# A change to a kernel

A Trainium2 kernel in raw Bass. Each change is traced through the code before it is run; then its result is given, and at the end why.

## The inputs

From the reference program:

~~~python
kernel_name = 'mk_vit_tower_cls_d2_tok_img1024_r4_51289d'
~~~

The reference program's inputs, by name, type and shape:

~~~text
x: float32 [4, 1, 512, 256]
cls_tok: float32 [1, 1, 256]
L0_tok_w_qkv: float32 [768, 256]
L0_tok_b_qkv: float32 [768]
L0_tok_w_out: float32 [256, 256]
L0_tok_b_out: float32 [256]
L0_attn_wq_w: float32 [256, 256]
L0_attn_wq_b: float32 [256]
L0_attn_wk_w: float32 [256, 256]
L0_attn_wk_b: float32 [256]
L0_attn_wv_w: float32 [256, 256]
L0_attn_wv_b: float32 [256]
L0_attn_wo_w: float32 [256, 256]
L0_attn_wo_b: float32 [256]
L0_ffn_moe_router: float32 [256, 8]
L0_ffn_moe_w13: float32 [8, 256, 1024]
L0_ffn_moe_w2: float32 [8, 512, 256]
L1_attn_Wq: float32 [256, 256]
L1_attn_bq: float32 [256]
L1_attn_Wk: float32 [256, 256]
L1_attn_bk: float32 [256]
L1_attn_Wv: float32 [256, 256]
L1_attn_bv: float32 [256]
L1_attn_Wo: float32 [256, 256]
L1_attn_bo: float32 [256]
L1_ffn_gate_wi: float32 [256, 1024]
L1_ffn_gate_bi: float32 [1024]
L1_ffn_gate_wo: float32 [1024, 256]
L1_ffn_gate_bo: float32 [256]
L1_ffn_exp_wi: float32 [8, 256, 1024]
L1_ffn_exp_bi: float32 [8, 1024]
L1_ffn_exp_wo: float32 [8, 1024, 256]
L1_ffn_exp_bo: float32 [8, 256]
~~~

## The kernel

This version passes the check below. Parts that the changes do not touch are left out, as marked.

~~~python
from contextlib import ExitStack, contextmanager
from itertools import groupby
import numpy as np
import concourse.bass as bass
from concourse import mybir
F32 = mybir.dt.float32
BF16 = mybir.dt.bfloat16
U32 = mybir.dt.uint32
I32 = mybir.dt.int32
ALU = mybir.AluOpType
ACT = mybir.ActivationFunctionType
AX_X = mybir.AxisListType.X
P = 128
B = 4
S = 512
D = 256
DC = D // P
NH = 16
HD = D // NH
NQ = S // P
NT = B * NQ
G = 4
HG = NH // G
STRIP = 32
SPLIT = 3
Q_ORDER = (2, 1, 0, 0, 0, 1)
K_ORDER = (0, 0, 0, 1, 2, 1)
PARTS = len(Q_ORDER)
NLOADS = len(list(groupby(Q_ORDER))) + len(list(groupby(K_ORDER))) + 1
E = 8
EPS = 1e-5
MASKED = -1e30
TAKEN = -3e38
K_TOP = 32
# ... lines 35 to 45 left out
EARLY = 3
FINISH_AFTER = 4
class Chip:
# ... lines 49 to 61 left out
        for dst, src in pairs:
            eng.dma_start(dst, src).then_inc(self.fetched, 16)
        self.fetches += len(pairs)
    def sbuf(self, stack, name, shape, dt):
        return stack.enter_context(self.nc.sbuf_tensor(name, shape, dt))
    def psum(self, stack, name, shape, dt=F32):
        return stack.enter_context(self.nc.psum_tensor(name, shape, dt))
    def sem(self, stack, name):
        sem = self.nc.alloc_semaphore(name)
        if stack is not self.stack:
            self.stage_sems.append(sem)
        return sem
def constants(c):
    nc = c.nc
    c.ident = c.sbuf(c.stack, "ident", [P, P], F32)
    c.ident_bf = c.sbuf(c.stack, "ident_bf", [P, P], BF16)
    c.mask_qk = c.sbuf(c.stack, "mask_qk", [P, P], BF16)
    c.mask_kq = c.sbuf(c.stack, "mask_kq", [P, P], BF16)
    c.pick_cls = c.sbuf(c.stack, "pick_cls", [B, B, P], F32)
    c.before = c.sbuf(c.stack, "before", [P, P], BF16)
# ... lines 82 to 88 left out
    with c.stage() as st:
        filled = c.sem(st, "const_filled")
        with nc.Block() as block:
            @block.gpsimd
            def _(pool):
# ... lines 94 to 104 left out
                pool.affine_select(out=c.mask_kq[:, :], in_=c.mask_kq[:, :], compare_op=ALU.is_ge, fill=MASKED,
                                   base=0, pattern=[[1, P]], channel_multiplier=-1).then_inc(filled, 1)
# ... lines 107 to 111 left out
                pool.memset(c.before[:, :], 1.0).then_inc(filled, 1)
# ... lines 113 to 118 left out
                pool.iota(c.steps[:, :], pattern=[[P, NT + 1]], base=0, channel_multiplier=0,
                          allow_small_or_imprecise_dtypes=True).then_inc(filled, 1)
                pool.wait_ge(filled, 17)
                pool.affine_select(out=c.before[:, :], in_=c.before[:, :], compare_op=ALU.is_gt, fill=0.0,
                                   base=0, pattern=[[1, P]], channel_multiplier=-1).then_inc(filled, 1)
                pool.affine_select(out=c.valid[:, NT:NT + 1], in_=c.valid[:, NT:NT + 1], compare_op=ALU.is_ge,
                                   fill=0.0, base=B - 1, pattern=[[0, 1]], channel_multiplier=-1).then_inc(filled, 1)
                pool.wait_ge(filled, 19)
def load_step(sp, c, b, g, q, k, v, loaded):
    heads = slice(g * HG, g * HG + HG)
    for dst, parts, order in ((q, c.qd[b], Q_ORDER), (k, c.kd[k.shape[2]][b], K_ORDER)):
        at = 0
        for part, run in groupby(order):
            n = len(list(run))
            src = parts[part:part + 1, :, heads, :]
            if n > 1:
                src = src.broadcast_to([n, HD, HG, dst.shape[2]])
# ... lines 136 to 145 stand in the diff
        hi = c.sbuf(st, f"{tag}_hi", [P, 4, S + 1], BF16)
        mid = c.sbuf(st, f"{tag}_mid", [P, 4, S + 1], BF16)
# ... lines 148 to 153 stand in the diff
            plain = c.sbuf(st, f"{tag}_plain", [P, 2, S], F32)
        ps = c.psum(st, f"{tag}_ps", [P, 2, S])
        ps_rot = c.psum(st, f"{tag}_ps_rot", [P, 2, S])
        ps_v = c.psum(st, f"{tag}_ps_v", [P, 2, S])
        ps_c = c.psum(st, f"{tag}_ps_c", [P, 2, S])
# ... lines 159 to 165 left out
        rest_ok = c.sem(st, f"{tag}_rest_ok")
        mid_ok = c.sem(st, f"{tag}_mid_ok")
        lo_ok = c.sem(st, f"{tag}_lo_ok")
        stored = [c.sem(st, f"{tag}_stored{i}") for i in range(4)]
# ... lines 170 to 175 stand in the diff
        block = st.enter_context(nc.Block())
        def span(k):
            return slice(0 if cls and k // 2 == 1 else 1, S + 1)
        @block.sync
        def _(sp):
            for i in range(4):
                sp.sem_inc(stored[i], 16)
            for b in range(B):
                for k in range(4):
                    which, gg = k // 2, k % 2
                    dst = (c.qd, c.kd[S + 1 if cls else S])[which]
                    for part, (tile, ok, free) in enumerate(((hi, hi_ok, 0), (mid, mid_ok, 0), (lo, lo_ok, 2))):
                        sp.wait_ge(ok, b * 4 + (k + 1 + free))
# ... lines 189 to 198 stand in the diff
        def _(pe):
            pe.wait_ge(c.fetched, fetched)
            if cls:
# ... lines 202 to 209 left out
            for b in range(B):
                for k in range(4):
                    which, gg = k // 2, k % 2
                    pe.wait_ge(full_ok, b * 4 + (k + 1))
                    for ch in range(DC):
                        mm = pe.matmul(ps[:, k % 2, :], w[:, ch, which * D + gg * P:which * D + gg * P + P],
                                       c.xt[:, ch, b, 1:S + 1], start=ch == 0, stop=ch == DC - 1)
                    if rope:
                        at = (3 + which) * D + gg * P
# ... lines 219 to 228 left out
        def _(dve):
# ... lines 230 to 235 left out
            if cls:
                dve.wait_ge(cls_mm, 1)
                for gg in range(DC):
                    dve.tensor_scalar(kcls[:, gg, :], ps_c[:, 0, gg * B:gg * B + B], qkb[:, gg, 1:2], None,
# ... lines 240 to 245 stand in the diff
                dve.wait_ge(tables, 2)
            per_image = 4 * turns + (2 if cls else 0)
            def split(b, k):
# ... lines 249 to 251 left out
                dve.tensor_tensor(rest[:, k % 2, span(k)], full[:, k % 2, span(k)], hi[:, k, span(k)],
                                  ALU.subtract).then_inc(rest_ok, 1)
                n = b * NQ + k
                dve.wait_ge(v_mm, n + 1)
                dve.tensor_tensor(va[:, bass.ds(n, 1), :, 0:HD].rearrange("p a h d -> p (a h) d"),
                                  ps_v[:, k % 2, 0:D].rearrange("p (h d) -> p h d", d=HD),
                                  vb[:, :].rearrange("p (h d) -> p h d", d=HD), ALU.add).then_inc(v_ok, 1)
            def image(b, before):
                done = 0
                for k in range(4):
# ... lines 262 to 265 left out
                    if cls and which == 1:
                        dve.tensor_copy(full[:, k % 2, 0:1], kcls[:, gg, bass.ds(b, 1)]).then_inc(turn_ok, 1)
                        done += 1
                    if rope:
                        dve.scalar_tensor_tensor(out=plain[:, k % 2, :], in0=ps[:, k % 2, :],
                                                 scalar=qkb[:, gg, which:which + 1], in1=cos[:, which, :],
                                                 op0=ALU.add, op1=ALU.mult).then_inc(turn_ok, 1)
# ... lines 273 to 293 left out
        def _(act):
            def second_part(b, k):
                act.wait_ge(rest_ok, b * 4 + (k + 3))
                act.activation(mid[:, k, span(k)], rest[:, k % 2, span(k)], ACT.Copy).then_inc(mid_ok, 1)
            def image(b, before):
                for k in range(4):
                    act.wait_ge(full_ok, b * 4 + (k + 3))
                    act.wait_ge(stored[k], b * step_stores + 16)
                    act.activation(hi[:, k, span(k)], full[:, k % 2, span(k)], ACT.Copy).then_inc(hi_ok, 1)
                    if k:
                        second_part(b, k - 1)
                    elif before:
                        second_part(b - 1, 3)
            image(0, False)
            with act.Fori(1, B) as b:
                image(b, True)
            second_part(B - 1, 3)
        @block.gpsimd
        def _(pool):
# ... lines 313 to 318 stand in the diff
                    pool.tensor_tensor(lo[:, k, span(k)], rest[:, k % 2, span(k)], mid[:, k, span(k)],
                                       ALU.subtract).then_inc(lo_ok, 1)
def attend(c, tag, causal, clear=False, fetch=()):
    nc = c.nc
    k0 = 1 if causal else 0
    units = NQ * HG
    plan = FIRST_PASS[causal]
    with c.stage() as st:
        qs = [c.sbuf(st, f"{tag}_qs{i}", [P, HG, S], BF16) for i in range(G)]
        ks = [c.sbuf(st, f"{tag}_ks{i}", [P, HG, S + k0], BF16) for i in range(G)]
        vs = [c.sbuf(st, f"{tag}_vs{i}", [P, NQ, P], F32) for i in range(G)]
        et = c.sbuf(st, f"{tag}_et", [P, 2, HG, S], F32)
        pv_rows = c.sbuf(st, f"{tag}_pv_rows", [P, S], F32)
        rowmax = c.sbuf(st, f"{tag}_rowmax", [P, 2, units], F32)
        top = c.sbuf(st, f"{tag}_top", [P, units], F32)
        cls_raw = c.sbuf(st, f"{tag}_cls_raw", [P, units], F32)
# ... lines 335 to 337 left out
        p_cls = c.sbuf(st, f"{tag}_p_cls", [P, 2, units], F32)
        v_cls = c.sbuf(st, f"{tag}_v_cls", [P, B, D], F32)
        cls_part = c.sbuf(st, f"{tag}_cls_part", [P, NQ, HG, HD], F32)
        raw = c.sbuf(st, f"{tag}_raw", [P, NQ, HG, HD], F32)
        den = c.sbuf(st, f"{tag}_den", [P, units], F32)
        rden = c.sbuf(st, f"{tag}_rden", [P, units], F32)
        ps_st = c.psum(st, f"{tag}_ps_st", [P, HG, S])
        ps_s = c.psum(st, f"{tag}_ps_s", [P, 2, S])
        ps_pv = c.psum(st, f"{tag}_ps_pv", [P, S])
# ... lines 347 to 349 left out
        loaded = [c.sem(st, f"{tag}_loaded{i}") for i in range(G)]
        ready = c.sem(st, f"{tag}_ready")
        vcls_mm = c.sem(st, f"{tag}_vcls_mm")
        cls_row = c.sem(st, f"{tag}_cls_row")
        s_mm = c.sem(st, f"{tag}_s_mm")
        max_ok = c.sem(st, f"{tag}_max_ok")
        neg_chain = c.sem(st, f"{tag}_neg_chain")
        fin_chain = c.sem(st, f"{tag}_fin_chain")
        vcls_ok = c.sem(st, f"{tag}_vcls_ok")
        neg_ok = c.sem(st, f"{tag}_neg_ok")
# ... lines 360 to 366 left out
        pv_mm = c.sem(st, f"{tag}_pv_mm")
        pv_out = c.sem(st, f"{tag}_pv_out")
        bt_mm = c.sem(st, f"{tag}_bt_mm")
        fin_ok = c.sem(st, f"{tag}_fin_ok")
        block = st.enter_context(nc.Block())
        def keys(qt):
            return (qt + 1) * P if causal else S
        def q_from(kt):
            return kt * P if causal else 0
        def over_steps(eng, step):
            step(0, 0, False, True, True)
            with eng.Fori(0, B - 1) as b:
                for g in range(1, G + 1):
                    step(b, g, True, True, True)
            for g in range(1, G):
                step(B - 1, g, True, g + 1 < G, g + 2 < G)
# ... lines 383 to 442 left out
            def values(b, g, kt):
                pe.wait_ge(exp_ok, b * (G * 8) + (g * 8 + 2 * kt + 4))
                if kt == 0:
                    pe.wait_ge(fin_ok, b * G + (g + 1))
                for h in range(HG):
                    mm = pe.matmul(ps_pv[h * STRIP:h * STRIP + STRIP, q_from(kt):],
                                   vs[g % G][:, kt, h * STRIP:h * STRIP + STRIP],
                                   et[:, kt % 2, h, q_from(kt):], start=kt == 0, stop=kt == NQ - 1)
                mm.then_inc(pv_mm, 1)
# ... lines 452 to 458 left out
                def scores(n):
                    if more:
                        score_units(b, g + 1, range(ahead[0], ahead[0] + n))
                    ahead[0] += n
# ... lines 463 to 512 left out
            def step(b, g, before, more, more2):
                for kt in range(NQ):
                    act.wait_ge(pv_mm, b * (G * NQ) + (g * NQ + kt + 1))
                    for pr in range(2):
                        act.wait_ge(st_mm, b * (G * 8) + (g * 8 + 2 * kt + pr + 1))
                        act.activation(et[:, kt % 2, 2 * pr:2 * pr + 2, q_from(kt):],
                                       ps_st[:, 2 * pr:2 * pr + 2, q_from(kt):], ACT.Exp).then_inc(exp_ok, 1)
                act.wait_ge(pv_mm, b * (G * NQ) + (g * NQ + NQ + 2))
                act.activation(pv_rows[:, :], ps_pv[:, :], ACT.Copy).then_inc(pv_out, 1)
                if more:
                    neg_copy(b, g + 1)
                if more and causal:
                    cls_exp(b, g + 1)
# ... lines 526 to 533 left out
        def _(dve):
# ... lines 535 to 542 left out
            def negate(b, g):
                base = b * (G * n_neg) + g * n_neg
                dve.wait_ge(max_ok, b * (G * units) + (g * units + units + 2))
                src = rowmax[:, g % 2, :]
                if causal:
                    dve.wait_ge(cls_mm, b * G + (g + 1))
                    dve.tensor_copy(cls_raw[:, :], ps_cls[:, 0:units]).then_inc(neg_chain, 1)
                    dve.wait_ge(neg_chain, base + 1)
                    dve.tensor_tensor(top[:, :], src, cls_raw[:, :], ALU.max).then_inc(neg_chain, 1)
                    dve.wait_ge(neg_chain, base + 2)
                    src = top[:, :]
                dve.tensor_scalar(neg[:, :, 0], src, -1.0, None, ALU.mult).then_inc(neg_chain, 1)
                dve.wait_ge(neg_chain, base + (3 if causal else 1))
                dve.scalar_tensor_tensor(out=neg[:, :, 1], in0=src, scalar=-1.0, in1=neg[:, :, 0],
                                         op0=ALU.mult, op1=ALU.subtract).then_inc(neg_ok, 1)
                if causal:
                    dve.wait_ge(neg_ok, b * G + (g + 2))
                    dve.tensor_tensor(neg_sum[:, :], neg[:, :, 0], neg[:, :, 1], ALU.add).then_inc(neg_chain, 1)
                    dve.wait_ge(neg_chain, base + 4)
                    dve.wait_ge(pcls_ok, b * G + (g + 1))
                    dve.tensor_tensor(cls_score[:, :], cls_raw[:, :], neg_sum[:, :], ALU.add
                                      ).then_inc(sc_ok, 1)
# ... lines 565 to 599 left out
            def step(b, g, before, more, more2):
                if more:
                    maxima(b, g + 1, range(EARLY, EARLY + FINISH_AFTER))
                if before:
                    finish(b, g - 1)
                if more:
                    maxima(b, g + 1, range(EARLY + FINISH_AFTER, units))
                    negate(b, g + 1)
                if more2:
                    maxima(b, g + 2, range(EARLY - 1))
                if more:
                    neg_copy(b, g + 1)
                if more2:
                    maxima(b, g + 2, range(EARLY - 1, EARLY))
            dve.memset(neg[:, :, :], 0.0).then_inc(ready, 1)
            for i in range(2):
                dve.memset(ks[i][PARTS * HD:P, :, :], 1.0).then_inc(ready, 1)
            dve.wait_ge(ready, G + 1)
            dve.sem_inc(max_ok, 2)
            dve.sem_inc(pv_mm, 2)
            dve.sem_inc(fin_ok, 1)
            dve.sem_inc(neg_ok, 1)
            dve.sem_inc(pcls_ok, 1)
            if causal:
                dve.wait_ge(vcls_mm, 1)
                dve.tensor_copy(v_cls[:, :, :], ps_st[:, :, 0:D]).then_inc(vcls_ok, 1)
                dve.tensor_copy(c.ctx[0:B, NT, :], c.vcls[:, :]).then_inc(cls_row, 1)
            maxima(0, 0, range(units))
            negate(0, 0)
            maxima(0, 1, range(EARLY - 1))
            neg_copy(0, 0)
# ... lines 631 to 919 stand in the diff
    tiles = NT + (1 if cls else 0)
    with c.stage() as st:
        wo = c.sbuf(st, f"{tag}_wo", [P, DC, D], F32)
# ... lines 923 to 930 left out
        xn = keep if keep is not None else c.sbuf(st, f"{tag}_xn", [P, n_all, D], F32)
        ps_t = c.psum(st, f"{tag}_ps_t", [P, 2, S])
        ps_o = c.psum(st, f"{tag}_ps_o", [P, 2, S])
        ps_x = c.psum(st, f"{tag}_ps_x", [P, 2, S])
        w_in = c.sem(st, f"{tag}_wo_in")
        t_mm = c.sem(st, f"{tag}_t_mm")
        t_out = c.sem(st, f"{tag}_t_out")
# ... lines 938 to 958 left out
            def turn(n):
                r = rows(n)
                if n >= 2:
                    pe.wait_ge(t_out, n - 1)
                for ch in range(DC):
                    mm = pe.transpose(ps_t[:, n % 2, ch * P:ch * P + r], c.ctx[0:r, n, ch * P:ch * P + P],
                                      c.ident[0:r, 0:r])
                mm.then_inc(t_mm, 1)
# ... lines 967 to 1065 left out
        base = c.sbuf(st, f"{tag}_base", [P, n_all + 1, E], F32)
        begin = c.sbuf(st, f"{tag}_begin", [P, E + 1], F32)
        tiles = c.sbuf(st, f"{tag}_tiles", [P, E], F32)
# ... lines 1069 to 1071 left out
        mine = c.sbuf(st, f"{tag}_mine", [P, 2, n_all, E], F32)
        at = c.sbuf(st, f"{tag}_at", [P, 2, n_all], F32)
# ... lines 1074 to 1155 left out
        rows = c.sbuf(st, f"{tag}_rows", [P, 2, D], F32)
# ... lines 1157 to 1346 left out
        rows = c.sbuf(st, f"{tag}_rows", [P, 2, D], F32)
# ... lines 1348 to 1839 left out
def norm(c, tag, fetch):
    nc = c.nc
    with c.stage() as st:
# ... lines 1843 to 1847 left out
        ps_t = c.psum(st, f"{tag}_ps_xt", [P, 2, S])
# ... lines 1849 to 1854 left out
        t_mm = c.sem(st, f"{tag}_xt_mm")
        t_out = c.sem(st, f"{tag}_xt_out")
# ... lines 1857 to 1876 left out
        def _(pe):
            for n in range(NT + 1):
# ... lines 1879 to 1885 left out
                mm.then_inc(t_mm, 1)
        @block.scalar
        def _(act):
            act.wait_ge(aggr_ok, NT + 1)
            act.wait_ge(eps_ok, 1)
            act.activation(rstd[:, :], mv[:, :, 1], ACT.Sqrt, bias=eps[:, 0:1]).then_inc(std_ok, 1)
            for n in range(NT + 1):
                act.wait_ge(t_mm, n + 1)
                src = ps_t[:, n % 2, 0:DC * P].rearrange("p (c t) -> p c t", c=DC)
                if n < NT:
                    at = 1 + (n % NQ) * P
                    act.activation(c.xt[:, :, n // NQ, at:at + P], src, ACT.Copy).then_inc(t_out, 1)
                else:
                    act.activation(c.xt[:, :, :, 0], src[:, :, 0:B], ACT.Copy).then_inc(t_out, 1)
# ... lines 1900 to 1905 left out
def program(nc, a, out):
    with ExitStack() as stack:
        c = Chip(nc, stack)
        c.qd = nc.dram_tensor("q_parts", [B, SPLIT, HD, NH, S], BF16, kind="Internal").ap()
# ... lines 1910 to 1915 stand in the diff
        c.h = c.sbuf(stack, "h", [P, NT + 1, D], F32)
        c.vcls = c.sbuf(stack, "vcls", [B, D], F32)
        c.row = c.sbuf(stack, "row", [P, 2, NT + 1], U32)
# ... lines 1919 to 1922 left out
        c.ctx = c.sbuf(stack, "ctx", [P, NT + 1, D], F32)
        with ExitStack() as wide:
# ... lines 1925 to 1929 left out
            load_patches(c, a["x_t"], a["cls"], get_tok)
            project(c, "tok", *w_tok, cls=False)
# ... lines 1932 to 1986 left out
    scale = np.float32(2500.0) ** (np.float32(2.0) * np.arange(half, dtype=np.float32) / np.float32(HD))
# ... lines 1988 to 2019 left out
~~~

## The check

Each version is built for the chip and then run in the instruction-level simulator with its race detector on. The run must end, and the outputs must be finite and agree with the reference within bounds. A version can fail by a data race, a semaphore race, a deadlock, NaN or inf, wrong values, a read of memory that it has not written, or a refusal by the build. The simulator fills memory that was never written with NaN and refuses most reads of bytes that still belong to an earlier tile. The race detector takes semaphore waits and drains, with what follows from them, as order. Queue order serves between TensorE's matmuls and transposes, except in the row-tile case below; on another engine it does not order a compute instruction's write after an earlier compute instruction's read, whatever the distance. It also counts as data races, when nothing orders them, two engines on one PSUM bank and 32-partition quadrant, reads included; two matmuls from different row tiles of one tiling mode into one bank and quadrant; and two Pool instructions in which different Q7 cores both read or both write the same 16 partitions, the cores being counted from each operand's start partition. A wait on an engine's compute instruction covers its earlier compute instructions. Most reads of SBUF or PSUM bytes last written under another tensor's name are refused, padding included.

## Change 1, to the kernel above

~~~diff
--- before.py
+++ after.py
@@ -136,10 +136,12 @@
             sp.dma_start(dst[at * HD:(at + n) * HD, :, :], src.rearrange("i d h t -> (i d) h t") if n == 1 else src
                          ).then_inc(loaded, 16)
             at += n
-    sp.dma_start(v[:, :, :], c.vd[b, g]).then_inc(loaded, 16)
+    if v is not None:
+        sp.dma_start(v[:, :, :], c.vd[b, g]).then_inc(loaded, 16)
 def project(c, tag, w, qkb, vb, cls, rope=None):
     nc = c.nc
     turns = 2 if rope else 0
+    by_position = cls and not rope
     with c.stage() as st:
         full = c.sbuf(st, f"{tag}_full", [P, 2, S + 1], F32)
         rest = c.sbuf(st, f"{tag}_rest", [P, 2, S + 1], F32)
@@ -148,6 +150,7 @@
         lo = c.sbuf(st, f"{tag}_lo", [P, 4, S + 1], BF16)
         kcls = c.sbuf(st, f"{tag}_kcls", [P, DC, B], F32)
         va = c.sbuf(st, f"{tag}_va", [P, NT, NH, STRIP], F32)
+        vc = c.sbuf(st, f"{tag}_vc", [B, NH, STRIP], F32)
         if rope:
             cos, sin = rope
             turned = c.sbuf(st, f"{tag}_turned", [P, 2, S], F32)
@@ -170,6 +173,8 @@
         v_mm = c.sem(st, f"{tag}_v_mm")
         v_ok = c.sem(st, f"{tag}_v_ok")
         v_ones = c.sem(st, f"{tag}_v_ones")
+        vc_ones = c.sem(st, f"{tag}_vc_ones")
+        vc_ok = c.sem(st, f"{tag}_vc_ok")
         v_out = c.sem(st, f"{tag}_v_out")
         step_stores = 16 * SPLIT
         fetched = 16 * c.fetches
@@ -189,10 +194,21 @@
                         sp.dma_start(dst[b, part, :, gg * 8:gg * 8 + 8, :].rearrange("d h t -> h d t"),
                                      tile[:, k, span(k)]).then_inc(stored[k], 16)
                 sp.wait_ge(v_ok, 2 + (b + 1) * NQ)
-                for g in range(G):
-                    sp.dma_start(c.vd[b, g], va[:, b * NQ:b * NQ + NQ, g * HG:g * HG + HG, :].rearrange(
-                        "p n h s -> p n (h s)")).then_inc(v_out, 16)
-            sp.wait_ge(v_out, 16 * G * B)
+                if by_position:
+                    rows = va[:, b * NQ:b * NQ + NQ, :, :].rearrange("p n (g h) s -> p n g (h s)", g=G)
+                    sp.dma_start(c.vp[b, :, 0:1, 1:, :].rearrange("g p n w -> p n g w"), rows[P - 1:P]
+                                 ).then_inc(v_out, 16)
+                    for g in range(G):
+                        sp.dma_start(c.vp[b, g, 1:, 0:NQ, :], rows[0:P - 1, :, g, :]).then_inc(v_out, 16)
+                else:
+                    for g in range(G):
+                        sp.dma_start(c.vd[b, g], va[:, b * NQ:b * NQ + NQ, g * HG:g * HG + HG, :].rearrange(
+                            "p n h s -> p n (h s)")).then_inc(v_out, 16)
+            if by_position:
+                sp.wait_ge(vc_ok, 1)
+                sp.dma_start(c.vp[:, :, 0, 0, :], vc[:, :, :].rearrange("b (g h) s -> b g (h s)", g=G)
+                             ).then_inc(v_out, 16)
+            sp.wait_ge(v_out, 16 * (G * B + (B + 1 if by_position else 0)))
             for i in range(4):
                 sp.wait_ge(stored[i], 16 + B * step_stores)
         @block.tensor
@@ -240,6 +256,9 @@
                                       ALU.add).then_inc(cls_done, 1)
                 dve.tensor_tensor(c.vcls[:, :], ps_c[0:B, 1, 0:D], vb[0:B, :], ALU.add).then_inc(cls_done, 1)
                 dve.wait_ge(cls_done, DC + 1)
+            if by_position:
+                dve.wait_ge(vc_ones, 2)
+                dve.tensor_copy(vc[:, :, 0:HD], c.vcls[:, :].rearrange("b (h d) -> b h d", d=HD)).then_inc(vc_ok, 1)
             if rope:
                 dve.tensor_scalar(cos[:, 0, :], cos[:, 0, :], QSCALE, None, ALU.mult).then_inc(tables, 1)
                 dve.tensor_scalar(sin[:, 0, :], sin[:, 0, :], QSCALE, None, ALU.mult).then_inc(tables, 1)
@@ -313,6 +332,10 @@
             pool.memset(va[:, :, :, :], 0.0).then_inc(v_ones, 1)
             pool.wait_ge(v_ones, 1)
             pool.memset(va[:, :, :, HD:HD + 1], 1.0).then_inc(v_ones, 1)
+            if by_position:
+                pool.memset(vc[:, :, :], 0.0).then_inc(vc_ones, 1)
+                pool.wait_ge(vc_ones, 1)
+                pool.memset(vc[:, :, HD:HD + 1], 1.0).then_inc(vc_ones, 1)
             with pool.Fori(0, B) as b:
                 for k in range(4):
                     pool.wait_ge(mid_ok, b * 4 + (k + 1))
@@ -631,289 +654,290 @@
             maxima(0, 1, range(EARLY - 1, EARLY))
             over_steps(dve, step)
             finish(B - 1, G - 1)
+def load_by_position(sp, c, b, g, v, loaded):
+    sp.dma_start(v[:, 0:NQ, :], c.vp[b, g, :, 0:NQ, :]).then_inc(loaded, 16)
+    sp.dma_start(v[0:1, NQ:, :], c.vp[b, g, 0:1, NQ:, :]).then_inc(loaded, 16)
 def attend_top(c, tag):
     nc = c.nc
-    units = NQ * HG
-    pairs = units // 2
-    rounds = K_TOP // 8
-    ops = 2 * rounds
+    QS = STRIP
+    per_step = S // QS
+    units = B * G * per_step
+    blocks = units // 4
     WIDE = S + 1
+    SLOTS = 4
+    KEPT = 8
     with c.stage() as st:
         qs = [c.sbuf(st, f"{tag}_qs{i}", [P, HG, S], BF16) for i in range(2)]
         ks = [c.sbuf(st, f"{tag}_ks{i}", [P, HG, WIDE], BF16) for i in range(2)]
-        vs = [c.sbuf(st, f"{tag}_vs{i}", [P, NQ, P], F32) for i in range(2)]
-        largest = c.sbuf(st, f"{tag}_largest", [P, 4, rounds, 8], F32)
-        raw = c.sbuf(st, f"{tag}_raw", [P, 4, WIDE], F32)
+        vs = [c.sbuf(st, f"{tag}_vs{i}", [P, NQ + 1, P], F32) for i in range(2)]
+        raw8 = c.sbuf(st, f"{tag}_raw8", [P, 4, 8], F32)
+        neg_max = c.sbuf(st, f"{tag}_neg_max", [P, 4], F32)
+        e8 = c.sbuf(st, f"{tag}_e8", [P, 4, 8], F32)
+        next8 = c.sbuf(st, f"{tag}_next8", [P, 2, 3, 8], F32)
+        e = c.sbuf(st, f"{tag}_e", [P, KEPT, WIDE], F32)
         left = c.sbuf(st, f"{tag}_left", [P, 4, WIDE], F32)
-        neg_max = c.sbuf(st, f"{tag}_neg_max", [P, 4], F32)
-        e_all = c.sbuf(st, f"{tag}_e_all", [P, 4, WIDE], F32)
-        e_left = c.sbuf(st, f"{tag}_e_left", [P, 2, WIDE], F32)
-        prob = c.sbuf(st, f"{tag}_prob", [P, 2, HG, WIDE], F32)
-        prob_t = c.sbuf(st, f"{tag}_prob_t", [P, 2, HG, S], F32)
+        prob_t = c.sbuf(st, f"{tag}_prob_t", [P, 2, NQ, HG, P], F32)
+        tail_t = c.sbuf(st, f"{tag}_tail_t", [1, 2, P], F32)
         pv_rows = c.sbuf(st, f"{tag}_pv_rows", [P, P], F32)
-        back = c.sbuf(st, f"{tag}_back", [P, HG, STRIP], F32)
-        v_cls = c.sbuf(st, f"{tag}_v_cls", [P, B, D], F32)
-        cls_part = c.sbuf(st, f"{tag}_cls_part", [P, HG, HD], F32)
-        den = c.sbuf(st, f"{tag}_den", [P, NT, NH], F32)
+        ctx = c.sbuf(st, f"{tag}_raw_ctx", [P, NT, NH, HD + 1], F32)
         rden = c.sbuf(st, f"{tag}_rden", [P, NT, NH], F32)
-        ps_s = c.psum(st, f"{tag}_ps_s", [P, 2, 2 * S])
+        ps = c.psum(st, f"{tag}_ps_s", [P, (SLOTS + 1) * S])
         ps_t = c.psum(st, f"{tag}_ps_pt", [P, 2, S])
-        ps_pv = c.psum(st, f"{tag}_ps_pv", [P, S])
-        ps_back = c.psum(st, f"{tag}_ps_back", [P, S])
+        ps_o = c.psum(st, f"{tag}_ps_pv", [P, S])
+        ps_pv, ps_back, ps_tail = ps_o[:, 0:P], ps_o[:, P:2 * P], ps_o[0:1, 2 * P:3 * P]
         loaded = [c.sem(st, f"{tag}_loaded{i}") for i in range(2)]
-        vcls_mm = c.sem(st, f"{tag}_vcls_mm")
-        vcls_ok = c.sem(st, f"{tag}_vcls_ok")
+        masks_ok = c.sem(st, f"{tag}_masks_ok")
         s_mm = c.sem(st, f"{tag}_s_mm")
-        raw_ok = c.sem(st, f"{tag}_raw_ok")
+        max_ok = c.sem(st, f"{tag}_max_ok")
+        neg_ok = c.sem(st, f"{tag}_neg_ok")
+        e_ok = c.sem(st, f"{tag}_e_ok")
+        e8_ok = c.sem(st, f"{tag}_e8_ok")
         pick = c.sem(st, f"{tag}_pick")
-        neg_ok = c.sem(st, f"{tag}_neg_ok")
-        all_ok = c.sem(st, f"{tag}_all_ok")
         left_ok = c.sem(st, f"{tag}_left_ok")
+        pad_ok = c.sem(st, f"{tag}_pad_ok")
         prob_ok = c.sem(st, f"{tag}_prob_ok")
-        t_mm = c.sem(st, f"{tag}_pt_mm")
-        t_out = c.sem(st, f"{tag}_pt_out")
+        t_mm = c.sem(st, f"{tag}_prob_mm")
+        t_out = c.sem(st, f"{tag}_prob_out")
+        tail_ok = c.sem(st, f"{tag}_tail_ok")
         pv_mm = c.sem(st, f"{tag}_pv_mm")
         pv_out = c.sem(st, f"{tag}_pv_out")
         bt_mm = c.sem(st, f"{tag}_bt_mm")
         back_ok = c.sem(st, f"{tag}_back_ok")
-        part_ok = c.sem(st, f"{tag}_part_ok")
-        fin_ok = c.sem(st, f"{tag}_fin_ok")
-        scale_ok = c.sem(st, f"{tag}_scale_ok")
+        den_ok = c.sem(st, f"{tag}_den_ok")
+        ctx_ok = c.sem(st, f"{tag}_ctx_ok")
         block = st.enter_context(nc.Block())
-        def keys(qt):
-            return (qt + 1) * P
-        def row(i, qt):
-            return ps_s[:, i, S - 1:S + keys(qt)]
-        def unit(b, g, u):
-            return b * (G * units) + (g * units + u)
-        def group(b, g, qt):
-            return b * (G * NQ) + (g * NQ + qt)
-        def picked(b, g, k, j, i):
-            return b * (G * pairs * 2 * ops) + ((g * pairs + k) * 2 * ops + 2 * j + i + 1 + 4 * ops)
-        def ahead(do, b, g, k, more):
-            if k + 2 < pairs:
-                do(b, g, k + 2)
-            elif more:
-                do(b, g + 1, k + 2 - pairs)
-        def with_before(b, g, before):
-            for k in range(pairs):
-                yield k, ((b, g, k - 1) if k else (b, g - 1, pairs - 1) if before else None)
-        def over_steps(eng, step):
-            step(0, 0, False, True)
-            with eng.Fori(0, B - 1) as b:
-                for g in range(1, G + 1):
-                    step(b, g, True, True)
-            for g in range(1, G):
-                step(B - 1, g, True, g + 1 < G)
+        def at(U):
+            return U // per_step, U % per_step
+        def keys(U):
+            return 1 + QS * (U % per_step + 1)
+        def bank(U):
+            return (U % SLOTS + U % SLOTS // (SLOTS - 1)) * S
+        def row(U):
+            return ps[:, bank(U) - 1:bank(U) + S] if keys(U) > S else ps[:, bank(U):bank(U) + keys(U)]
+        def chunks(U):
+            return U % per_step // 4 + 1
         @block.sync
         def _(sp):
             for s in range(B * G):
                 b, g = s // G, s % G
                 if s >= 2:
-                    sp.wait_ge(pv_mm, 2 + NQ * (s - 1))
-                load_step(sp, c, b, g, qs[s % 2], ks[s % 2], vs[s % 2], loaded[s % 2])
+                    sp.wait_ge(pv_mm, NQ * (s - 1))
+                load_step(sp, c, b, g, qs[s % 2], ks[s % 2], None, loaded[s % 2])
+                load_by_position(sp, c, b, g, vs[s % 2], loaded[s % 2])
         @block.tensor
         def _(pe):
-            def score_pair(b, g, k):
-                q, kk = qs[g % 2], ks[g % 2]
-                qt = 2 * k // HG
-                if k == 0:
-                    pe.wait_ge(loaded[g % 2], b * (32 * NLOADS) + 16 * NLOADS * (g // 2 + 1))
-                for i in range(2):
-                    h = (2 * k + i) % HG
-                    pe.wait_ge(raw_ok, unit(b, g, 2 * k + i + 1))
-                    lhs = q[0:PARTS * HD, h, qt * P:qt * P + P]
-                    pe.matmul(ps_s[:, i, S - 1:S], lhs, kk[0:PARTS * HD, h, 0:1], start=True, stop=True)
-                    pe.matmul(ps_s[:, i, S:S + keys(qt)], lhs, kk[0:PARTS * HD, h, 1:1 + keys(qt)],
-                              start=True, stop=False)
-                    pe.matmul(ps_s[:, i, S + qt * P:S + qt * P + P], c.ident_bf[:, :], c.mask_qk[:, :],
-                              start=False, stop=True).then_inc(s_mm, 1)
-            def turn_pair(b, g, k):
-                qt = 2 * k // HG
-                for i in range(2):
-                    u = 2 * k + i
-                    pe.wait_ge(prob_ok, unit(b, g, u + 5))
-                    pe.wait_ge(t_out, unit(b, g, u + 1))
-                    for ch in range(qt + 1):
-                        mm = pe.transpose(ps_t[:, i, ch * P:ch * P + P],
-                                          prob[:, qt % 2, u % HG, 1 + ch * P:1 + ch * P + P], c.ident[:, :])
-                    mm.then_inc(t_mm, 1)
-            def values(b, g, qt):
-                pe.wait_ge(t_out, unit(b, g, qt * HG + HG + 2))
-                for ch in range(qt + 1):
-                    for h in range(HG):
-                        mm = pe.matmul(ps_pv[h * STRIP:h * STRIP + STRIP, 0:P],
-                                       vs[g % 2][:, ch, h * STRIP:h * STRIP + STRIP],
-                                       prob_t[:, qt % 2, h, ch * P:ch * P + P], start=ch == 0, stop=ch == qt)
+            def scores(U):
+                s, j = at(U)
+                q, k = qs[s % 2], ks[s % 2]
+                own = keys(U) - QS
+                base = bank(U)
+                if j == 0:
+                    pe.wait_ge(loaded[s % 2], 16 * (NLOADS + 1) * (s // 2 + 1))
+                if U >= SLOTS:
+                    pe.wait_ge(e_ok, U - SLOTS + 1)
+                for h in range(HG):
+                    lanes = slice(QS * h, QS * h + QS)
+                    mine = slice(QS * j, QS * j + QS)
+                    first = 0
+                    if own + QS > S:
+                        pe.matmul(ps[lanes, base - 1:base], q[0:PARTS * HD, h, mine], k[0:PARTS * HD, h, 0:1],
+                                  start=True, stop=True)
+                        first = 1
+                    pe.matmul(ps[lanes, base:base + own - first], q[0:PARTS * HD, h, mine],
+                              k[0:PARTS * HD, h, first:own], start=True, stop=True)
+                    mm = pe.matmul(ps[lanes, base + own - first:base + own - first + QS], q[:, h, mine],
+                                   k[:, h, own:own + QS], start=True, stop=True)
+                mm.then_inc(s_mm, 1)
+            def turn(U):
+                s, j = at(U)
+                J = j // 4
+                pe.wait_ge(pad_ok, U + 1)
+                pe.wait_ge(prob_ok, U + 1)
+                if U >= 2:
+                    pe.wait_ge(t_out, U - 1)
+                if j % 4 == 3:
+                    if U >= 4:
+                        pe.wait_ge(back_ok, U // 4)
+                    pe.transpose(ps_tail, e[:, U % KEPT, P * (J + 1):P * (J + 1) + 1], c.ident[:, :])
+                for ch in range(J + 1):
+                    mm = pe.transpose(ps_t[:, U % 2, ch * P:ch * P + P], e[:, U % KEPT, ch * P:ch * P + P],
+                                      c.ident[:, :])
+                mm.then_inc(t_mm, 1)
+            def values(n):
+                s, J = n // NQ, n % NQ
+                v = vs[s % 2]
+                pe.wait_ge(t_out, 4 * n + 4)
+                pe.wait_ge(tail_ok, n + 1)
+                for h in range(HG):
+                    lanes = slice(QS * h, QS * h + QS)
+                    for ch in range(J + 1):
+                        pe.matmul(ps_pv[lanes, :], v[:, ch, lanes], prob_t[:, n % 2, ch, h, :],
+                                  start=ch == 0, stop=False)
+                    mm = pe.matmul(ps_pv[lanes, P - QS:P], v[0:1, J + 1, lanes], tail_t[:, n % 2, lanes],
+                                   start=False, stop=True)
                 mm.then_inc(pv_mm, 1)
-                pe.wait_ge(pv_out, group(b, g, qt + 1))
-                pe.transpose(ps_back[:, 0:P], pv_rows[:, :], c.ident[:, :]).then_inc(bt_mm, 1)
-            def use(b, g, k):
-                turn_pair(b, g, k)
-                if 2 * k % HG == HG - 2:
-                    values(b, g, 2 * k // HG)
-            def step(b, g, before, more):
-                for k, last in with_before(b, g, before):
-                    ahead(score_pair, b, g, k, more)
-                    if last:
-                        use(*last)
-            for b in range(B):
-                mm = pe.matmul(ps_s[:, b // 2, b % 2 * S:b % 2 * S + D], c.pick_cls[:, b, :], c.vcls[:, :],
-                               start=True, stop=True)
-            mm.then_inc(vcls_mm, 1)
-            pe.wait_ge(vcls_ok, 2)
-            score_pair(0, 0, 0)
-            score_pair(0, 0, 1)
-            over_steps(pe, step)
-            use(B - 1, G - 1, pairs - 1)
+                pe.wait_ge(pv_out, n + 1)
+                pe.transpose(ps_back, pv_rows[:, :], c.ident[:, :]).then_inc(bt_mm, 1)
+            def use(U):
+                turn(U)
+                if U % 4 == 3:
+                    values(U // 4)
+            pe.wait_ge(masks_ok, 2 + 2 * HG)
+            for U in range(4):
+                scores(U)
+            for U in range(4, units, 2):
+                scores(U)
+                if U >= 6:
+                    use(U - 6)
+                    use(U - 5)
+                scores(U + 1)
+            for U in range(units - 6, units):
+                use(U)
         @block.scalar
         def _(act):
-            def copy_pair(b, g, k):
-                qt = 2 * k // HG
-                for i in range(2):
-                    act.wait_ge(s_mm, unit(b, g, 2 * k + i + 1))
-                    act.wait_ge(pick, picked(b, g, k, 1, i) - 4 * ops)
-                    act.wait_ge(all_ok, unit(b, g, 2 * k + i + 1))
-                    act.activation(raw[:, 2 * (k % 2) + i, 0:1 + keys(qt)], row(i, qt), ACT.Copy
-                                   ).then_inc(raw_ok, 1)
-            def use(b, g, k):
-                qt = 2 * k // HG
-                w = 1 + keys(qt)
-                for i in range(2):
-                    u = 2 * k + i
-                    act.wait_ge(t_mm, unit(b, g, u + 9))
-                    act.wait_ge(pv_mm, group(b, g, qt + 1))
-                    act.activation(prob_t[:, qt % 2, u % HG, 0:w - 1], ps_t[:, i, 0:w - 1], ACT.Copy
-                                   ).then_inc(t_out, 1)
-                if 2 * k % HG == HG - 2:
-                    act.wait_ge(pv_mm, group(b, g, qt + 3))
-                    act.activation(pv_rows[:, :], ps_pv[:, 0:P], ACT.Copy).then_inc(pv_out, 1)
-                    act.wait_ge(bt_mm, group(b, g, qt + 1))
-                    act.wait_ge(fin_ok, group(b, g, qt + 1))
-                    act.activation(back[:, :, :], ps_back[:, 0:P].rearrange("p (h s) -> p h s", s=STRIP),
-                                   ACT.Copy).then_inc(back_ok, 1)
-            def step(b, g, before, more):
-                for k, last in with_before(b, g, before):
-                    qt = 2 * k // HG
-                    w = 1 + keys(qt)
-                    for i in range(2):
-                        u, j = 2 * k + i, 2 * (k % 2) + i
-                        act.wait_ge(neg_ok, unit(b, g, u + 5))
-                        act.wait_ge(prob_ok, unit(b, g, u + 1))
-                        act.activation(e_all[:, j, 0:w], raw[:, j, 0:w], ACT.Exp, bias=neg_max[:, j:j + 1]
-                                       ).then_inc(all_ok, 1)
-                    ahead(copy_pair, b, g, k, more)
-                    for i in range(2):
-                        u, j = 2 * k + i, 2 * (k % 2) + i
-                        act.wait_ge(pick, picked(b, g, k, ops - 1, i))
-                        act.wait_ge(prob_ok, unit(b, g, u + 3))
-                        act.activation(e_left[:, i, 0:w], left[:, j, 0:w], ACT.Exp, bias=neg_max[:, j:j + 1]
-                                       ).then_inc(left_ok, 1)
-                    if last:
-                        use(*last)
-            act.sem_inc(raw_ok, 2)
-            act.sem_inc(all_ok, 4)
-            act.sem_inc(left_ok, 4)
-            act.sem_inc(t_out, 2)
-            act.wait_ge(vcls_ok, 2)
-            copy_pair(0, 0, 0)
-            copy_pair(0, 0, 1)
-            over_steps(act, step)
-            use(B - 1, G - 1, pairs - 1)
+            def expo(U):
+                if U >= KEPT:
+                    act.wait_ge(t_mm, U - KEPT + 1)
+                act.wait_ge(neg_ok, U + 1)
+                act.activation(e[:, U % KEPT, 0:keys(U)], row(U), ACT.Exp, bias=neg_max[:, U % 4:U % 4 + 1]
+                               ).then_inc(e_ok, 1)
+                act.activation(e8[:, U % 4, :], raw8[:, U % 4, :], ACT.Exp, bias=neg_max[:, U % 4:U % 4 + 1]
+                               ).then_inc(e8_ok, 1)
+            def turned(U):
+                s, j = at(U)
+                J, n = j // 4, U // 4
+                act.wait_ge(t_mm, U + 1)
+                if n >= 2:
+                    act.wait_ge(pv_mm, n - 1)
+                if j % 4 == 3:
+                    act.activation(tail_t[:, n % 2, :], ps_tail, ACT.Copy).then_inc(tail_ok, 1)
+                act.activation(prob_t[:, n % 2, 0:J + 1, :, QS * (j % 4):QS * (j % 4) + QS],
+                               ps_t[:, U % 2, 0:P * (J + 1)].rearrange("p (c h q) -> p c h q", h=HG, q=QS),
+                               ACT.Copy).then_inc(t_out, 1)
+            def returned(n):
+                s, J = n // NQ, n % NQ
+                b, g = s // G, s % G
+                act.wait_ge(pv_mm, n + 1)
+                if n:
+                    act.wait_ge(bt_mm, n)
+                act.activation(pv_rows[:, :], ps_pv, ACT.Copy).then_inc(pv_out, 1)
+                act.wait_ge(bt_mm, n + 1)
+                act.activation(ctx[:, b * NQ + J, g * HG:g * HG + HG, :],
+                               ps_back.rearrange("p (h s) -> p h s", s=STRIP)[:, :, 0:HD + 1], ACT.Copy
+                               ).then_inc(back_ok, 1)
+            def use(U):
+                turned(U)
+                if U % 4 == 3:
+                    returned(U // 4)
+            expo(0)
+            expo(1)
+            for U in range(2, units, 2):
+                expo(U)
+                expo(U + 1)
+                if U >= 4:
+                    use(U - 4)
+                    use(U - 3)
+            use(units - 2)
+            use(units - 1)
         @block.gpsimd
         def _(pool):
-            def use(b, g, k):
-                qt = 2 * k // HG
-                w = 1 + keys(qt)
-                for i in range(2):
-                    u = 2 * k + i
-                    pool.wait_ge(left_ok, unit(b, g, u + 5))
-                    pool.wait_ge(t_mm, unit(b, g, u + 1))
-                    pool.wait_ge(fin_ok, group(b, g, qt + 1))
-                    pool.tensor_tensor(prob[:, qt % 2, u % HG, 0:w], e_all[:, 2 * (k % 2) + i, 0:w],
-                                       e_left[:, i, 0:w], ALU.subtract).then_inc(prob_ok, 1)
-            def finish(b, g, qt):
-                p_cls = prob[:, qt % 2, :, 0:1]
-                image, columns = b + g // G, slice(g % G * HG * HD, (g % G + 1) * HG * HD)
-                n = image * NQ + qt
-                pool.wait_ge(prob_ok, unit(b, g, qt * HG + HG + 4))
-                pool.nop(nofuse=True)
-                pool.tensor_tensor(cls_part[:, :, :], p_cls.broadcast_to([P, HG, HD]),
-                                   v_cls[:, bass.ds(image, 1), columns].rearrange("p a (h d) -> p (a h) d", d=HD),
-                                   ALU.mult).then_inc(part_ok, 1)
-                pool.wait_ge(back_ok, group(b, g, qt + 1))
-                pool.wait_ge(part_ok, 2 * group(b, g, qt) + 1)
-                pool.nop(nofuse=True)
-                pool.tensor_tensor(den[:, bass.ds(n, 1), g % G * HG:g % G * HG + HG].rearrange("p a h -> p (a h)"),
-                                   back[:, :, HD], prob[:, qt % 2, :, 0], ALU.add).then_inc(part_ok, 1)
-                pool.wait_ge(part_ok, 2 * group(b, g, qt) + 2)
-                pool.nop(nofuse=True)
-                pool.tensor_tensor(c.ctx[:, bass.ds(n, 1), columns].rearrange("p a (h d) -> p (a h) d", d=HD),
-                                   back[:, :, 0:HD], cls_part[:, :, :], ALU.add).then_inc(fin_ok, 1)
-            def step(b, g, before, more):
-                for k, last in with_before(b, g, before):
-                    for i in range(2):
-                        u, j = 2 * k + i, 2 * (k % 2) + i
-                        pool.wait_ge(pick, picked(b, g, k, 0, i))
-                        pool.wait_ge(left_ok, unit(b, g, u + 1))
-                        pool.nop(nofuse=True)
-                        pool.tensor_scalar(neg_max[:, j:j + 1], largest[:, j, 0, 0:1], -1.0, None, ALU.mult
-                                           ).then_inc(neg_ok, 1)
-                    if last:
-                        if last[2] % 2 == 0 and (before or k > 1):
-                            finish(*((last[0], last[1], last[2] // 2 - 1) if last[2] else
-                                     (last[0], last[1] - 1, NQ - 1)))
-                        use(*last)
-            pool.sem_inc(prob_ok, 4)
-            pool.sem_inc(fin_ok, 1)
-            pool.wait_ge(vcls_ok, 2)
-            over_steps(pool, step)
-            use(B - 1, G - 1, pairs - 1)
-            finish(B - 1, G - 1, NQ - 1)
+            def negate(U):
+                pool.wait_ge(max_ok, U + 1)
+                if U >= 4:
+                    pool.wait_ge(e8_ok, U - 3)
+                pool.tensor_scalar(neg_max[:, U % 4:U % 4 + 1], raw8[:, U % 4, 0:1], -1.0, None, ALU.mult
+                                   ).then_inc(neg_ok, 1)
+            def pad(U):
+                if U >= KEPT:
+                    pool.wait_ge(t_mm, U - KEPT + 1)
+                if keys(U) < P * chunks(U):
+                    pool.memset(e[:, U % KEPT, keys(U):P * chunks(U)], 0.0).then_inc(pad_ok, 1)
+                else:
+                    pool.sem_inc(pad_ok, 1)
+            def subtract(U):
+                w = keys(U)
+                pool.wait_ge(left_ok, U + 1)
+                pool.tensor_tensor(e[:, U % KEPT, 0:w], e[:, U % KEPT, 0:w], left[:, U % 4, 0:w], ALU.subtract
+                                   ).then_inc(prob_ok, 1)
+            def scale(b):
+                pool.wait_ge(den_ok, b + 1)
+                for n in range(b * NQ, b * NQ + NQ):
+                    pool.tensor_tensor(c.ctx[:, n, :].rearrange("p (h d) -> p h d", d=HD), ctx[:, n, :, 0:HD],
+                                       rden[:, n, :].rearrange("p (h a) -> p h a", a=1).broadcast_to([P, NH, HD]),
+                                       ALU.mult).then_inc(ctx_ok, 1)
+            for U in range(4):
+                pad(U)
+            negate(0)
+            negate(1)
+            for U in range(2, units, 2):
+                if U >= 4:
+                    subtract(U - 4)
+                    subtract(U - 3)
+                negate(U)
+                negate(U + 1)
+                if U + 2 < units:
+                    pad(U + 2)
+                    pad(U + 3)
+                if U % (units // B) == 8 and U > 8:
+                    scale(U // (units // B) - 1)
+            subtract(units - 2)
+            subtract(units - 1)
+            scale(B - 1)
         @block.vector
         def _(dve):
-            def step(b, g):
-                for k in range(pairs):
-                    qt = 2 * k // HG
-                    w = 1 + keys(qt)
-                    for j in range(ops):
-                        for i in range(2):
-                            u, at = 2 * k + i, 2 * (k % 2) + i
-                            src = raw[:, at, 0:w] if j < 2 else left[:, at, 0:w]
-                            if j == 0:
-                                dve.wait_ge(raw_ok, unit(b, g, u + 3))
-                                dve.wait_ge(pick, picked(b, g, k, ops - 1, i) - 4 * ops)
-                                dve.wait_ge(neg_ok, unit(b, g, u + 1))
-                            else:
-                                dve.wait_ge(pick, picked(b, g, k, j - 1, i))
-                            if j == 1:
-                                dve.wait_ge(left_ok, unit(b, g, u + 1))
-                            dve.nop(nofuse=True)
-                            if j % 2 == 0:
-                                ins = dve.max(largest[:, at, j // 2, :], src)
-                            else:
-                                ins = dve.match_replace(left[:, at, 0:w], largest[:, at, j // 2, :], src, TAKEN)
-                            ins.then_inc(pick, 1)
-            dve.sem_inc(pick, 4 * ops)
-            dve.sem_inc(neg_ok, 4)
-            dve.sem_inc(t_mm, 8)
-            dve.sem_inc(pv_mm, 2)
-            dve.wait_ge(vcls_mm, 1)
+            def largest(U):
+                dve.wait_ge(s_mm, U + 1)
+                dve.max(raw8[:, U % 4, :], row(U)).then_inc(max_ok, 1)
+            def take_first(U):
+                w = keys(U)
+                dve.wait_ge(e_ok, U + 1)
+                dve.wait_ge(e8_ok, U + 1)
+                if U >= 4:
+                    dve.wait_ge(prob_ok, U - 3)
+                dve.match_replace(left[:, U % 4, 0:w], e8[:, U % 4, :], e[:, U % KEPT, 0:w], 0.0).then_inc(pick, 1)
+            def find(U, step):
+                dve.wait_ge(pick, U // 2 * 12 + 2 * (step - 1) + 1 + U % 2)
+                dve.max(next8[:, U % 2, step // 2, :], left[:, U % 4, 0:keys(U)]).then_inc(pick, 1)
+            def take(U, step):
+                w = keys(U)
+                dve.wait_ge(pick, U // 2 * 12 + 2 * (step - 1) + 1 + U % 2)
+                ins = dve.match_replace(left[:, U % 4, 0:w], next8[:, U % 2, step // 2 - 1, :], left[:, U % 4, 0:w], 0.0)
+                ins.then_inc(left_ok if step == 6 else pick, 1)
+            def denominators(b):
+                dve.wait_ge(back_ok, NQ * G * (b + 1))
+                tiles = slice(b * NQ, b * NQ + NQ)
+                dve.reciprocal(rden[:, tiles, :], ctx[:, tiles, :, HD]).then_inc(den_ok, 1)
             for i in range(2):
-                dve.tensor_copy(v_cls[:, 2 * i:2 * i + 2, :], ps_s[:, i, :].rearrange("p (a n) -> p a n", a=2)[:, :, 0:D]
-                                ).then_inc(vcls_ok, 1)
-            dve.tensor_copy(c.ctx[0:B, NT, :], c.vcls[:, :]).then_inc(scale_ok, 1)
-            with dve.Fori(0, B) as b:
-                for g in range(G):
-                    step(b, g)
-            dve.wait_ge(fin_ok, 1 + B * G * NQ)
-            dve.reciprocal(rden[:, :, :], den[:, :, :]).then_inc(scale_ok, 1)
-            dve.wait_ge(scale_ok, 2)
-            for n in range(NT):
-                ctx_n = c.ctx[:, n, :].rearrange("p (h d) -> p h d", d=HD)
-                dve.tensor_tensor(ctx_n, ctx_n,
-                                  rden[:, n, :].rearrange("p (h a) -> p h a", a=1).broadcast_to([P, NH, HD]),
-                                  ALU.mult).then_inc(scale_ok, 1)
+                dve.tensor_copy(qs[i][PARTS * HD:P, :, :].rearrange("p h (a t) -> p (h a) t", t=QS),
+                                c.ident_bf[PARTS * HD:P, PARTS * HD:P].rearrange("p (a t) -> p a t", a=1).broadcast_to(
+                                    [QS, HG * per_step, QS])).then_inc(masks_ok, 1)
+                for h in range(HG):
+                    dve.tensor_copy(ks[i][PARTS * HD:P, h, 1:].rearrange("p (a t) -> p a t", t=QS),
+                                    c.mask_qk[PARTS * HD:P, PARTS * HD:P].rearrange("p (a t) -> p a t", a=1
+                                                                                    ).broadcast_to([QS, per_step, QS])
+                                    ).then_inc(masks_ok, 1)
+            dve.tensor_copy(c.ctx[0:B, NT, :], c.vcls[:, :]).then_inc(masks_ok, 1)
+            largest(0)
+            largest(1)
+            for U in range(0, units, 2):
+                pair = (U, U + 1)
+                for u in pair:
+                    take_first(u)
+                for u in pair:
+                    find(u, 1)
+                if U + 2 < units:
+                    largest(U + 2)
+                    largest(U + 3)
+                for step in (2, 4):
+                    for u in pair:
+                        take(u, step)
+                    for u in pair:
+                        find(u, step + 1)
+                for u in pair:
+                    take(u, 6)
+                if U % (units // B) == 6 and U > 6:
+                    denominators(U // (units // B) - 1)
+            denominators(B - 1)
 def attend_out(c, tag, wo_dram, bo_dram, residual, cls, keep=None, fetch=()):
     nc = c.nc
     n_all = NT + 1
@@ -1910,6 +1934,7 @@
         c.kd = {w: nc.dram_tensor(f"k{w}_parts", [B, SPLIT, HD, NH, w], BF16, kind="Internal").ap()
                 for w in (S, S + 1)}
         c.vd = nc.dram_tensor("v_rows", [B, G, P, NQ, P], F32, kind="Internal").ap()
+        c.vp = nc.dram_tensor("v_by_position", [B, G, P, NQ + 1, P], F32, kind="Internal").ap()
         c.xs = {t: nc.dram_tensor(f"{t}_xs", [TILES * P, D], F32, kind="Internal").ap() for t in ("moe", "last")}
         c.ys = {t: nc.dram_tensor(f"{t}_ys", [TILES * P, D], F32, kind="Internal").ap() for t in ("moe", "last")}
         constants(c)
~~~

### Trace

1. The diff, hunk by hunk.
- `load_step`: the v load becomes optional.
- `project`: adds `by_position`, `vc`, `vc_ones`, `vc_ok`; stores to `c.vp` on `v_out`; DVE fills `vc`; Pool memsets `vc`.
- `load_by_position`: two loads from `c.vp`.
- `attend_top`: rewritten with 256 units of 32 queries × 4 heads. PSUM is `ps` (5 banks), `ps_t` (2), `ps_o` (1). New semaphores include `masks_ok`, `max_ok`, `e_ok`, `e8_ok`, `pad_ok`, `tail_ok`, `den_ok`, `ctx_ok`.
- `program`: DRAM `c.vp` [4, 4, 128, 5, 128].

2. The `v_out` count. By position, each image issues 1 + 4 DMAs, plus one for `vc`: 4·5 + 1 = 21. The wait is 16·(16 + 4 + 1) = 16·21. They agree.

3. Who writes `c.vp`? Token row p of tile n sits at key n·128 + p + 1: rows 0..126 go to row p + 1, chunk n, and row 127 to row 0, chunk n + 1. The cls row goes to row 0, chunk 0. Chunk 4 is written only in row 0, and `v[0:1, NQ:, :]` loads only that. Pool fills `vc` before DVE's `wait_ge(vc_ones, 2)`, and SP waits on `vc_ok`. Which project calls are cls without rope is in left-out lines; nothing printed contradicts the split.

4. Load counts. Q_ORDER has 4 runs and K_ORDER 4, so NLOADS is 9. Without v there are 8 loads, plus 2 = 10, and PE waits `16 * (NLOADS + 1)` per turn. Step s waits `pv_mm` ≥ 4(s−1), which covers all values of step s−2 and the scores ahead of them on PE. Closed.

5. Score operands. `q` rows 96..127 hold a 32×32 identity, and `k` rows 96..127 from column 1 hold the mask block. `own` = 1 + 32j is never 0, so the unfilled column 0 of those rows is not read. At j = 15, U%4 is 3 and the bank is 4: column base−1 lies in the otherwise unused bank 3, then 480 + 32 columns fill bank 4. Other rows have at most 481 keys in banks 0, 1, 2 or 4. `masks_ok` reaches 10 before the cls-row copy adds an eleventh.

6. PSUM reuse. `scores(U)` waits `e_ok` U−3; that exp followed `neg_ok` and `max_ok`, so both readers of the slot are done. In bank 7, a tail transpose waits `back_ok` n, `values` waits `tail_ok`, and the back transpose waits `pv_out`. PE and ACT therefore alternate there. The chain's first matmul per quadrant has start set, and the one-row tail matmul adds onto set bits, as the Trainium skill's page "PSUM — Partial Sum Buffer" describes for a matmul without `first_mm`.

7. Could the one-row tail matmul clash with the 128-row ones as a different row tile? K = 1 and K = 128 both begin at row 0 and are different tiling modes. The check names row tiles of one mode, so no conflict follows from the printed text.

8. SBUF rings. `raw8`: `largest(U)` follows `take_first(U-2)`, which waited `e8_ok` U−1, past unit U−4. `e8`: ACT's `neg_ok` descends from `largest(U)`, issued after `take_first(U-4)`. `next8`: `find(U,1)` waits the pick of `take_first(U)`, which covers `take(U-2,6)`. `left`: `prob_ok` U−3. `e`: `t_mm` U−7. All closed.

9. Pick counts. Each pair gives 2·6 = 12 picks, and step 6 goes to `left_ok`. `find(0,1)` waits 1, `take(1,6)` waits 12. These agree, and 8 + 3·8 = 32 values are taken.

10. Does `pool.sem_inc(pad_ok, 1)` outrun an earlier memset? The skill's PSUM page says a sequencer increment may fire while earlier engine work is in flight, so the increment for unit 3 could land on `pad_ok` before that of memset 2. The data is still ordered: `turn(U)` also waits `prob_ok`, whose subtract follows `pad(U)` on Pool. A semaphore complaint remains possible, not certain.

11. Loop heads. PE at U = 6 runs scores(6), use(0), use(1), scores(7). Pool at U = 4 runs subtract(0), subtract(1) before negate(4). ACT at U = 4 runs expo(4), expo(5), use(0), use(1). Pool's pad(8) at U = 6 waits `t_mm` 1, given by turn(0), which needs subtract(0). A middle trip: `denominators(0)` at DVE U = 70 needs `back_ok` 16, from unit 63, which ACT uses in its U = 66 trip; `scale(0)` at Pool U = 72 follows. No cycle here.

12. Loop tails, with units = 256. PE: its last loop trip is U = 254, with use(248) and use(249); then `range(units - 6, units)` gives 250..255. All 256 units are turned.

13. Pool's tail. `for U in range(2, units, 2)` ends at U = 254 with `subtract(U - 4)`, `subtract(U - 3)`, that is 250 and 251. After the loop come only `subtract(units - 2)` and `subtract(units - 1)`, that is 254 and 255. Units 252 and 253 are never subtracted. Is there another place that increments `prob_ok`? None in the new `attend_top`: only `subtract` does. Its final value is 252 + 2 = 254.

14. ACT's tail has the same shape: U = 254 uses 250 and 251, then `use(units - 2)` and `use(units - 1)`. Units 252 and 253 are never copied, so `t_out` could reach at most 254.

15. PE against these. turn(252) waits `prob_ok` 253, supplied by subtract(254). turn(253) waits 254, supplied by subtract(255), and `t_out` 252, supplied by turned(251). turn(254) waits `prob_ok` 255, which no increment can supply. PE stops there; ACT's turned(254) waits `t_mm` 255 and stops as well. `back_ok` never reaches 64, so DVE's `denominators(3)` and Pool's `scale(3)` wait too.

16. Weighing. The missing pair of units blocks PE on every schedule, whatever the timing. The `pad_ok` increment is only a possible semaphore complaint, its data being ordered by `prob_ok`. The forecast is a hang at the last block of the last step.

Verdict before the run: it deadlocks (chance of passing: 3 in 100).

### Result

The version deadlocked.

~~~text
DeadlockException: Deadlock detected!
simulate(): machine quiescent with 10 timeline(s) still parked — deadlock:
  The program has branches, so an instruction said to be still to come may never run.
  Core 0: PE is stuck at I-14849 (EventSemaphore, just before kernel.py:763): top_prob_ok (Sem113) is 254 and must be >= 255. Everything found on this core that adds to it has run; PL I-18834 (TensorTensor, kernel.py:860) is the last in program order.
  Core 0: ACT is stuck at I-17031 (EventSemaphore, just before kernel.py:814): top_prob_mm (Sem114) is 254 and must be >= 255. PE I-14853 (Matmult, kernel.py:763) would add 1, but comes 4 instructions after I-14849, where PE is stuck; 1 more instruction would add to it.
  Core 0: DVE is stuck at I-23464 (Reciprocal, kernel.py:909): top_back_ok (Sem120) is 63 and must be >= 64. ACT I-17041 (Activation, kernel.py:825) would add 1, but comes 7 instructions after I-17031, where ACT is stuck.
  Core 0: SP is stuck at I-23477 (EventSemaphore, just after kernel.py:659): barrier_Pool_Activation_PE_DVE_SP_release (Sem97) is 0 and must be >= 1. PL I-23480 (EventSemaphore, just before kernel.py:59) wou
~~~

## Trying a fix

Steps 13 and 14 found it: `top_prob_ok` stops at 254 because Pool never subtracts units 252 and 253, and ACT's tail omits the same two. Both tails must run all four remaining units, in order; PE's already does.

~~~diff
--- before.py
+++ after.py
@@ -838,6 +838,6 @@
                     use(U - 4)
                     use(U - 3)
-            use(units - 2)
-            use(units - 1)
+            for U in range(units - 4, units):
+                use(U)
         @block.gpsimd
         def _(pool):
@@ -881,6 +881,6 @@
                 if U % (units // B) == 8 and U > 8:
                     scale(U // (units // B) - 1)
-            subtract(units - 2)
-            subtract(units - 1)
+            for U in range(units - 4, units):
+                subtract(U)
             scale(B - 1)
         @block.vector
~~~

Pool then gives `prob_ok` 256 increments and ACT gives `t_out` 256, so PE can turn units 254 and 255, `back_ok` reaches 64, and DVE's `denominators(3)` releases `scale(3)`. No buffer or semaphore is added. The main risk is a fault hidden by the hang: the `pad_ok` increment beside memsets in flight, or the one-row tail matmul. Since `prob_ok` orders the pad data, passing is likelier than not. Chance of passing: 77 in 100.

The patched version passed the check.

The run confirms that the version with both tails lengthened ends and passes; it was not run on a chip. The patch cures the fault: the missing subtractions and copies are now done, with only the waits that those calls carry themselves, and it gives up nothing of the change. Neither hunk was tested alone.

## Why change 1 failed

The deciding rule comes from the code: a wait above the total of all increments never ends. The Trainium skill's page "Debugging Trainium Hangs" lists unsatisfiable semaphore waits as a cause of hangs, so a chip would hang likewise. Before the change, Pool and ACT ran `over_steps` and then `use(B - 1, G - 1, pairs - 1)`: that lag was one pair, so one closing `use` emptied it, and Pool then ran `finish(B - 1, G - 1, NQ - 1)` for the last tile.

The trace in hindsight. The forecast of a hang at the last block was right; steps 13, 14 and 15 decided it and hold. The patched version keeps the `pool.sem_inc(pad_ok, 1)` of step 10 and passes, so the checker raises no complaint there, and likewise none about the one-row tail matmul of step 7; what a chip does with either was not tried. Step 3 rested partly on left-out lines for which project calls are cls without rope.

To carry over. When a software-pipelined loop is rewritten with a lag, list for each engine the units handled in the last trip and after the loop, and check that each semaphore's total reaches the last wait on it.
